# A change to a kernel

A Trainium2 kernel in raw Bass. Each change is traced through the code before it is run; then its result is given, and at the end why.

## The inputs

The reference program's inputs, by name, type and shape:

~~~text
L0_attn_x: float32 [8, 512, 512]
L0_attn_Wq: float32 [512, 1024]
L0_attn_Wk: float32 [512, 256]
L0_attn_Wv: float32 [512, 256]
L0_attn_Wo: float32 [1024, 512]
L0_attn_lambda_q1: float32 [32]
L0_attn_lambda_k1: float32 [32]
L0_attn_lambda_q2: float32 [32]
L0_attn_lambda_k2: float32 [32]
L0_attn_gn_w: float32 [1024]
L0_attn_gn_b: float32 [1024]
L0_ffn_gate_w: float32 [8, 512]
L0_ffn_w_gate: float32 [8, 512, 352]
L0_ffn_w_up: float32 [8, 512, 352]
L0_ffn_w_down: float32 [8, 352, 512]
~~~

## The kernel

This version passes the check below. Parts that the changes do not touch are left out, as marked.

~~~python
from contextlib import ExitStack
import math
import numpy as np
import concourse.bass as bass
from concourse import mybir
F32 = mybir.dt.float32
F32R = mybir.dt.float32r
BF16 = mybir.dt.bfloat16
I32 = mybir.dt.int32
U32 = mybir.dt.uint32
ALU = mybir.AluOpType
ACT = mybir.ActivationFunctionType
AX = mybir.AxisListType.X
P = 128
B, T, D = 8, 512, 512
H, KV, DH = 16, 4, 32
HD = 2 * DH
RK = H // KV
NT = T // P
DC = D // P
FC = H * HD // P
E, TOPK, I = 8, 2, 352
N = B * T
R = N + P
MT = (TOPK * N + E * (P - 1)) // P + 1
# ... lines 26 to 31 left out
UNITS = [(0, (0, 1)), (0, (2, 3)), (1, (0, 1)), (1, (2, 3))] + [(i, (h,)) for i in (2, 3) for h in range(RK)]
NU = len(UNITS)
UB = NU * KV
assert UB % 6 == 0
LAG_T, LAG_V = 3, 4
SEQ = [("q", 2), ("q", 3), ("k", 1), ("q", 4), ("q", 5), ("q", 6), ("q", 7), ("k", 0), ("q", 0), ("q", 1), ("v", 0), ("v", 1)]
PER = len(SEQ)
# ... lines 39 to 47 stand in the diff
for _i in range(NT):
    for _q in range(4):
        TAIL_PE[OP0 + 4 * _i + _q] = [("oproj", _i, _q)]
for _i in range(NT):
    TAIL_PE[OP0 + 19 + _i] = [("xT", _i)]
TAIL_PE[OP0 + 23] = [("logits", 0, 0)]
TAIL_PE[OP0 + 24] = [("logits", 0, 1)]
TAIL_PE[OP0 + 26] = [("rank", 0)]
TAIL_ORDER = [("ctxT", c) for c in range(FC)] + [("gn", 0)] + [("oproj", i) for i in range(NT)] \
    + [("xT", i) for i in range(NT)] + [("logits", 0), ("rank", 0)]
TAIL_N = len(TAIL_ORDER)
def layer_kernel(nc, x, xT_d, wT_d, wv_d, wo_d, lam_d, gnw_d, gnb_d, gate_d, wg_d, wu_d, wd_d,
                 rope_d, ident_d, identb_d, maskb_d, tri_d, avg_d, small_d, plan_d, out):
    x1_dram = nc.dram_tensor("x1_rows", [N, D], F32, kind="Internal").ap()
    xs_dram = nc.dram_tensor("expert_in_rows", [E * R, D], F32, kind="Internal").ap()
    ys_dram = nc.dram_tensor("expert_out_rows", [MT * P, D], F32, kind="Internal").ap()
    wsplit_dram = nc.dram_tensor("wqk_split", [P, NGRP, DC, 2, P], F32, kind="Internal").ap()
    xint_dram = nc.dram_tensor("xT_rows", [P, B, DC, T], F32, kind="Internal").ap()
# ... lines 66 to 96 left out
def attention_block(nc, x, xT_d, wT_d, wv_d, wo_d, lam_d, gnw_d, gnb_d, gate_d, rope_d,
                    ident_d, identb_d, maskb_d, tri_d, avg_d, small_d, x1_dram, xs_dram, wsplit_dram, xint_dram,
                    ident, ones, slots, wts, msum):
    with ExitStack() as ctx:
        def sb(name, shape, dt=F32):
            return ctx.enter_context(nc.sbuf_tensor(name, shape, dt))
        def pb(name, shape, dt=F32):
            return ctx.enter_context(nc.psum_tensor(name, shape, dt))
        def sem(name):
            return ctx.enter_context(nc.semaphore(name))
        wqk = [sb(f"wqk{r}", [P, DC, 2, P], F32R) for r in range(2)]
        wv = sb("wv", [P, DC, 2, KV * HD], F32R)
        wo = sb("wo", [P, FC, D])
        gate = sb("gate", [P, DC, E])
        rope_t = sb("rope_t", [P, 4, T])
# ... lines 112 to 118 left out
        lam_in = sb("lam_in", [P, 4, DH])
        lam_pr = sb("lam_pr", [P, 2, DH])
        lam_s = sb("lam_s", [P, 2])
        lam_e = sb("lam_e", [P, 2])
        neg_lam = sb("neg_lam", [P, 1])
        eps_t = sb("eps_t", [P, 1])
# ... lines 125 to 130 stand in the diff
        kT = [sb(f"kT{r}", [P, 2, T], F32R) for r in range(KV)]
        vnext = sb("vnext", [P, NT, KV * HD])
        vals = [sb(f"vals{r}", [P, NT, HD]) for r in range(KV)]
        neg_max = [sb(f"neg_max{r}", [P, 4]) for r in range(3)]
        sums = [sb(f"sums{r}", [P, NT, 2, RK]) for r in range(2)]
        rsum = [sb(f"rsum{r}", [P, NT, 2, RK]) for r in range(2)]
        rho = [sb(f"rho{r}", [P, NT, RK]) for r in range(2)]
        expd = [sb(f"expd{r}", [P, 1024]) for r in range(3)]
        mixed = [sb(f"mixed{r}", [P, 512]) for r in range(3)]
        probsT = [sb(f"probsT{r}", [P, 512]) for r in range(2)]
        ctxn = sb("ctxn", [P, NT, H * HD])
        ctxT = sb("ctxT", [P, FC, T])
# ... lines 143 to 152 left out
        x1 = sb("x1", [P, NT, D])
# ... lines 154 to 165 left out
        pr = sb("pr", [P, 2, NT, E])
        slotf = sb("slotf", [P, TOPK, NT])
        dl = sb("dl", [P, NT])
        ed = sb("ed", [P, NT])
# ... lines 170 to 176 stand in the diff
        lam_step = sem("lam_step")
        lam_exp = sem("lam_exp")
        lam_ready = sem("lam_ready")
        xT_in = sem("xT_in")
# ... lines 181 to 184 left out
        wh_ready = sem("wh_ready")
        wl_ready = sem("wl_ready")
        wsplit_early = sem("wsplit_early")
        wsplit_stored = sem("wsplit_stored")
# ... lines 189 to 195 stand in the diff
        lo_done = sem("lo_done")
        stacked = [sem(f"stacked{r}") for r in range(2)]
        scores_ready = sem("scores_ready")
        max_ready = sem("max_ready")
# ... lines 200 to 205 left out
        ctx_full = sem("ctx_full")
        ctx_scaled = sem("ctx_scaled")
# ... lines 208 to 224 left out
        scattered = sem("scattered")
# ... lines 226 to 228 left out
        def apart(e):
            e.sem_inc(waited, 1)
        def at_least(e, s, v):
            if not isinstance(v, int) or v > 0:
                e.wait_ge(s, v)
# ... lines 234 to 246 left out
        def fill_no(b, idx):
            return LEAD + PER * b + idx + 1
        def group_no(b, idx):
            return LEAD - 2 + NGRP * b + idx
        def half(b, idx):
            return (LEAD - 2 + idx) % 2
# ... lines 253 to 258 left out
        def tail_bank_free(e, b, *task):
            n = TAIL_ORDER.index(task)
            if n == 0:
                return
            before = TAIL_ORDER[n - 1]
            if before in ACT_TAIL:
                e.wait_ge(tail_act, b * len(ACT_TAIL) + ACT_TAIL.index(before) + 1)
            else:
                e.wait_ge(tail_dve, b * len(DVE_TAIL) + DVE_TAIL.index(before) + 1)
        def batches(eng, body, end):
            body(0, True, False)
            with eng.Fori(1, B - 1) as b:
                body(b, False, False)
            body(B - 1, False, True)
            end(B)
        def steps(b, first, last):
            for s in range(UB):
                yield s, s // NU, b * UB + s
        def lagged(b, s, lag, first):
# ... lines 278 to 286 stand in the diff
            sp.dma_start(x1[:], xT_d[:, 0]).then_inc(xT_in, 16)
            for i in range(3):
                sp.dma_start(raw_group(i), wT_d[:, i]).then_inc(wraw_in[min(i, 1)], 16)
            for dst, src in ((rope_t[:], rope_d), (lam_in[:], lam_d.unsqueeze(0).broadcast_to([P, 4, DH])),
                             (ident[:], ident_d), (identb[:], identb_d), (maskb[:], maskb_d)):
                sp.dma_start(dst, src).then_inc(consts_in, 16)
            sp.dma_start(raw_v, wv_d).then_inc(wraw_in[2], 16)
            for i in range(3, NGRP):
                sp.dma_start(raw_group(i), wT_d[:, i]).then_inc(wraw_in[3], 16)
# ... lines 296 to 301 stand in the diff
                for side, done in ((0, hi_done), (1, lo_done)):
                    sp.wait_ge(done, n + 1)
                    apart(sp)
                    for r in range(4):
                        if kind == "q":
# ... lines 307 to 311 left out
                        for k in blocks:
                            sp.dma_start(dst[k * DH:(k + 1) * DH, :].bitcast(F32),
                                         parts[r2][r * DH:(r + 1) * DH, side, :].bitcast(F32)).then_inc(stacked[r2], 16)
            for i, g in enumerate(HEAD[:LEAD - 2]):
                sp.wait_ge(wl_ready, i + 1)
# ... lines 317 to 322 stand in the diff
                sp.dma_start(wsplit_dram[:, SEQ.index(g)], HOME[g].bitcast(F32)).then_inc(wsplit_stored, 16)
            for b in range(1, B):
                sp.dma_start(xint_dram[:, b], xT_d[:, b]).then_inc(xint_in, 16)
            sp.wait_ge(wsplit_early, 16 * 2)
            sp.wait_ge(wsplit_stored, 16 * 8)
            def load_x(b):
                at_least(sp, x1_stored, 16 * b)
                apart(sp)
                at_least(sp, scattered, 16 * NT * TOPK * b)
                apart(sp)
                sp.dma_start(x1[:], x[b].rearrange("(i p) d -> p i d", p=P)).then_inc(x_in, 16)
            def store_x1(b):
                sp.wait_ge(x1_ready, NT * (b + 1))
                apart(sp)
                sp.dma_start(x1_dram[bass.ds(b * T, T), :].rearrange("(i p) d -> p i d", p=P), x1[:]) \
# ... lines 338 to 348 stand in the diff
                            sp.wait_ge(xint_in, 16 * (B - 1))
# ... lines 350 to 355 stand in the diff
                if not first:
                    store_x1(b - 1)
            def end(b):
                load_x(b - 1)
                store_x1(b - 1)
                sp.wait_ge(x1_stored, 16 * b)
# ... lines 362 to 424 stand in the diff
                if part == 0:
                    at_least(pe, prep_out, count - 1)
                if kind == "v":
                    here = slice((2 * j + part) * P, (2 * j + part + 1) * P)
                    o = prep[:, part * KV * HD:(part + 1) * KV * HD]
                    for c in range(DC):
                        nc.tensor.matmul(o, xh[:, c, here], wv[:, c, 0, :], start=(c == 0), stop=False)
                        nc.tensor.matmul(o, xh[:, c, here], wv[:, c, 1, :], start=False, stop=False)
                        mm = nc.tensor.matmul(o, xl[:, c, here], wv[:, c, 0, :], start=False, stop=(c == DC - 1))
                else:
                    for c in range(2 * part, 2 * part + 2):
                        nc.tensor.matmul(prep[:], w[:, c, 0, :], xh[:, c, :], start=(c == 0), stop=False)
                        nc.tensor.matmul(prep[:], w[:, c, 0, :], xl[:, c, :], start=False, stop=False)
                        mm = nc.tensor.matmul(prep[:], w[:, c, 1, :], xh[:, c, :], start=False, stop=(c == DC - 1))
                if part == 1:
                    mm.then_inc(prep_full, 1)
            def scores(b, s, u, kv):
                i, heads = UNITS[s % NU]
                if s % NU == 0:
                    idx = (-1, 1, 4, 6)[kv]
                    for k in (idx, idx - 1):
                        pe.wait_ge(stacked[half(b, k)], stack_total(b, k))
                at_least(pe, exp_done, u - 1)
                slot, w = (256, 256) if i < 2 else (512, P * (i + 1))
                for a, h in enumerate(heads):
                    for c in range(2):
                        o = (2 * a + c) * slot
                        nc.tensor.matmul(S[s % 2][:, o:o + w], qT[kv % 2][:, 2 * h + c, i * P:(i + 1) * P],
                                         kT[kv][:, c, 0:w], start=True, stop=False)
                        mm = nc.tensor.matmul(S[s % 2][:, o + i * P:o + (i + 1) * P], identb[:], maskb[:],
                                              start=False, stop=True)
                mm.then_inc(scores_ready, 1)
            def transposes(sl, u):
                i, heads = UNITS[sl % NU]
                pe.wait_ge(mix_ready, u + 1)
                at_least(pe, pT_out, u)
                for a in range(len(heads)):
                    for j in range(i + 1):
                        o = (a * (i + 1) + j) * P
                        mm = nc.tensor.transpose(PTp[:, o:o + P], mixed[sl % 3][:, a * 256 + j * P:a * 256 + (j + 1) * P],
                                                 ident[:])
                mm.then_inc(pT_full, 1)
            def values(sl, u):
                i, heads = UNITS[sl % NU]
                kv = sl // NU
                pe.wait_ge(pT_out, u + 1)
# ... lines 471 to 481 stand in the diff
                local = (sl // NU) * NT + UNITS[sl % NU][0]
                if isinstance(u, int):
                    return (u // UB) * KV * NT + local
                return batch_of(u, sl) * (KV * NT) + local
            batch_reg = [0]
            def batch_of(u, sl):
                return batch_reg[0] if sl < UB - LAG_V else batch_reg[0] - 1
            def tail_task(b, task):
                kind = task[0]
                if kind == "ctxT":
                    c = task[1]
                    if c % (FC // KV) == 0:
                        pe.wait_ge(ctx_scaled, (b * KV + c // (FC // KV) + 1) * NT)
                    tail_bank_free(pe, b, *task)
                    for i in range(NT):
                        mm = nc.tensor.transpose(tail[:, i * P:(i + 1) * P], ctxn[:, i, c * P:(c + 1) * P], ident[:])
                    mm.then_inc(tail_full, 1)
                elif kind == "gn":
                    pe.wait_ge(st_ready, b + 1)
                    tail_bank_free(pe, b, *task)
                    nc.tensor.matmul(tail[:, 0:2 * FC], avg[:], st2[:].rearrange("p c s -> p (c s)"),
                                     start=True, stop=True).then_inc(tail_full, 1)
                elif kind == "oproj":
# ... lines 505 to 508 left out
                    for c in range(2 * q, 2 * q + 2):
                        mm = nc.tensor.matmul(tail[:], ctxT[:, c, i * P:(i + 1) * P], wo[:, c, :],
                                              start=(c == 0), stop=(c == FC - 1))
                    if q == 3:
                        mm.then_inc(tail_full, 1)
                elif kind == "xT":
# ... lines 515 to 517 left out
                    for c in range(DC):
                        mm = nc.tensor.transpose(tail[:, c * P:(c + 1) * P], x1[:, i, c * P:(c + 1) * P], ident[:])
                    mm.then_inc(tail_full, 1)
                elif kind == "logits":
                    if task[2] == 0:
                        tail_bank_free(pe, b, "logits", 0)
                    for i in range(2 * task[2], 2 * task[2] + 2):
                        for c in range(DC):
                            mm = nc.tensor.matmul(tail[:, i * E:(i + 1) * E], ctxT[:, i, c * P:(c + 1) * P],
                                                  gate[:, c, :], start=(c == 0), stop=(c == DC - 1))
                    if task[2] == 1:
                        mm.then_inc(tail_full, 1)
                else:
                    pe.wait_ge(member_ready, b + 1)
                    tail_bank_free(pe, b, *task)
                    for i in range(NT):
# ... lines 534 to 537 left out
                        mm = nc.tensor.matmul(o, tri[:], member[:, i, :], start=False, stop=True)
                    mm.then_inc(tail_full, 1)
            def body(b, first, last):
                batch_reg[0] = b
                for s, kv, u in steps(b, first, last):
# ... lines 543 to 553 stand in the diff
                            pe.wait_ge(w_in[idx % 2], 16 * (b * (NGRP // 2) + idx // 2))
                        fill_part(*SEQ[idx], 0, wqk[idx % 2][:], fill_no(b, idx))
                    if not first:
                        for task in TAIL_PE.get(s, []):
                            tail_task(b - 1, task)
            def end(b):
                batch_reg[0] = b
                for s in range(LAG_V):
                    if s < LAG_T:
                        transposes(*lagged(b, s, LAG_T, False))
                    values(*lagged(b, s, LAG_V, False))
                for s in sorted(TAIL_PE):
                    for task in TAIL_PE[s]:
                        tail_task(b - 1, task)
            pe.wait_ge(xl_ready, 1)
            for i, (kind, j) in enumerate(HEAD):
                pe.wait_ge(wl_ready, min(i, LEAD - 2) + 1)
                for part in range(2):
                    fill_part(kind, j, part, HOME.get((kind, j)), i + 1)
# ... lines 573 to 575 left out
            batches(nc.tensor, body, end)
        @block.scalar
        def _(act):
            def take_v(j, count, before):
                act.wait_ge(prep_full, count)
                at_least(act, vals_ready, before)
                nc.scalar.activation(vnext[:, 2 * j:2 * j + 2, :].rearrange("p t f -> p (t f)"), prep[:], ACT.Copy) \
                  .then_inc(prep_out, 1)
            def exps(s, u):
                i, heads = UNITS[s % NU]
                kv = s // NU
# ... lines 587 to 596 left out
            def take_probsT(sl, u):
# ... lines 598 to 601 left out
                nc.scalar.activation(probsT[sl % 2][:, 0:w], PTp[:, 0:w], ACT.Copy).then_inc(pT_out, 1)
            def tail_task(b, task):
                kind = task[0]
                if kind == "ctxT":
                    c = task[1]
                    act.wait_ge(tail_full, tail_count(b, *task))
                    nc.scalar.activation(ctxT[:, c, :], tail[:], ACT.Copy).then_inc(tail_act, 1)
                elif kind == "xT":
                    act.wait_ge(tail_full, tail_count(b, *task))
                    nc.scalar.activation(ctxT[:, task[1], :], tail[:], ACT.Copy).then_inc(tail_act, 1)
                elif kind == "gn":
                    act.wait_ge(gvar_ready, b + 1)
                    nc.scalar.activation(gsd[:], gvar[:], ACT.Sqrt, bias=eps_t[:, 0:1]).then_inc(gsd_ready, 1)
                elif kind == "ln":
                    act.wait_ge(mv_ready, b + 1)
                    nc.scalar.activation(xsd[:], mv[:, :, 1], ACT.Sqrt, bias=eps_t[:, 0:1]).then_inc(xsd_ready, 1)
                elif kind == "wt":
                    act.wait_ge(dl_ready, b + 1)
                    nc.scalar.activation(ed[:], dl[:], ACT.Exp).then_inc(ed_ready, 1)
# ... lines 621 to 623 left out
            mine = {s: list(v) for s, v in TAIL_PE.items()}
# ... lines 625 to 628 left out
            def body(b, first, last):
                for s, kv, u in steps(b, first, last):
                    if lagged(b, s, LAG_T, first):
                        take_probsT(*lagged(b, s, LAG_T, first))
# ... lines 633 to 639 stand in the diff
                        for task in mine.get(s, []):
                            tail_task(b - 1, task)
            def end(b):
                for s in range(LAG_T):
                    take_probsT(*lagged(b, s, LAG_T, False))
                for s in sorted(mine):
                    for task in mine[s]:
                        tail_task(b - 1, task)
            round_x(0, x1[:])
            for i, g in enumerate(WORDER):
                act.wait_ge(wraw_in[(0, 1, 1, 2)[i] if i < 4 else 3], 16 * ((1, 2, 2, 1)[i] if i < 4 else 7))
                if g == "v":
                    nc.scalar.activation(wv[:, :, 0, :], raw_v, ACT.Copy).then_inc(wh_ready, 1)
                    continue
# ... lines 654 to 660 left out
            nc.scalar.activation(lam_e[:], lam_s[:], ACT.Exp).then_inc(lam_exp, 1)
            batches(nc.scalar, body, end)
        @block.vector
        def _(dve):
# ... lines 665 to 676 stand in the diff
                dve.wait_ge(scores_ready, u + 1)
                slot, w, k = (256 if i < 2 else 512), P * (i + 1), 2 * len(heads)
                v = S[s % 2][:, 0:k * slot].rearrange("p (k w) -> p k w", w=slot)[:, :, 0:w]
                nc.vector.tensor_reduce(neg_max[s % 3][:, 0:k], v, AX, ALU.max, negate=True).then_inc(max_ready, 1)
            def inverse_sums(sl, u):
                i, heads = UNITS[sl % NU]
                kv = sl // NU
                h0, nh = heads[0], len(heads)
                dve.wait_ge(exp_done, u + 1)
                L, Q = sums[kv % 2], rsum[kv % 2]
                nc.vector.reciprocal(Q[:, i, :, h0:h0 + nh], L[:, i, :, h0:h0 + nh]).then_inc(rsum_step, 1)
            def ratios(sl, u):
                i, heads = UNITS[sl % NU]
                kv = sl // NU
                h0, nh = heads[0], len(heads)
                L, Q, rr = sums[kv % 2], rsum[kv % 2], rho[kv % 2]
                dve.wait_ge(rsum_step, u + 1)
                nc.vector.scalar_tensor_tensor(out=rr[:, i, h0:h0 + nh], in0=L[:, i, 0, h0:h0 + nh],
                                               scalar=neg_lam[:, 0:1], in1=Q[:, i, 1, h0:h0 + nh],
                                               op0=ALU.mult, op1=ALU.mult).then_inc(rho_step, 1)
            def mix(sl, u):
                i, heads = UNITS[sl % NU]
                rr = rho[sl // NU % 2]
                slot, w = (256 if i < 2 else 512), P * (i + 1)
                dve.wait_ge(rho_step, u + 1)
                at_least(dve, pT_full, u - 2)
                for a, h in enumerate(heads):
                    e1 = expd[sl % 3][:, 2 * a * slot:2 * a * slot + w]
                    e2 = expd[sl % 3][:, (2 * a + 1) * slot:(2 * a + 1) * slot + w]
                    ins = nc.vector.scalar_tensor_tensor(out=mixed[sl % 3][:, a * 256:a * 256 + w], in0=e2,
                                                         scalar=rr[:, i, h:h + 1], in1=e1, op0=ALU.mult, op1=ALU.add)
                ins.then_inc(mix_ready, 1)
            def scale_out(b, sl, u):
                i, heads = UNITS[sl % NU]
                kv = sl // NU
                if heads[-1] != RK - 1:
                    return
                dve.wait_ge(ctx_full, u + 1)
# ... lines 715 to 721 stand in the diff
            def link(b, ins):
                links[0] += 1
                ins.then_inc(t_step, 1)
                dve.wait_ge(t_step, b * LINKS + links[0])
            def tail_work(b, what, j):
                if what == "bn":
                    dve.wait_ge(tail_act, b * len(ACT_TAIL) + j + 1)
                    ins = nc.vector.bn_stats(out=bn[:, j, :], in_=ctxT[:, j, :])
                    if j == FC - 1:
                        link(b, ins)
                        apart(dve)
                elif what == "gstats":
# ... lines 734 to 737 left out
                    link(b, nc.vector.tensor_tensor(st2[:, :, 1], st[:, :, 0], st[:, :, 0], ALU.mult))
# ... lines 739 to 759 left out
                elif what == "resid":
# ... lines 761 to 763 left out
                    nc.vector.tensor_tensor(x1[:, j, :], tail[:], x1[:, j, :], ALU.add).then_inc(tail_dve, 1)
# ... lines 765 to 770 left out
                elif what == "ln":
# ... lines 772 to 774 left out
                    nc.vector.tensor_scalar(x1[:, j, :], x1[:, j, :], mv[:, j, 0:1], xrs[:, j:j + 1],
                                            ALU.subtract, ALU.mult).then_inc(x1_ready, 1)
# ... lines 777 to 795 left out
                elif what == "slots":
# ... lines 797 to 811 left out
                    nc.vector.tensor_tensor(wts[:, here, 1], ed[:], wts[:, here, 0], ALU.mult)
            mine = {c + 4: [("bn", c)] for c in range(FC)}
            mine[11] = mine.get(11, []) + [("gstats", 0)]
# ... lines 815 to 823 left out
            mine[OP0 + 26] = [("slots", 0)]
            def body(b, first, last):
                links[0] = 0
                for s, kv, u in steps(b, first, last):
# ... lines 828 to 834 stand in the diff
                        inverse_sums(*lagged(b, s, 1, first))
                    if lagged(b, s, 2, first):
# ... lines 837 to 843 stand in the diff
                        low_x(b + 1, xl[:].bitcast(F32))
                    if not first:
                        for what, j in mine.get(s, []):
                            tail_work(b - 1, what, j)
            def end(b):
                links[0] = 0
                inverse_sums(*lagged(b, 0, 1, False))
                mix(*lagged(b, 0, 2, False))
                ratios(*lagged(b, 0, 1, False))
                mix(*lagged(b, 1, 2, False))
                for s in range(LAG_V + 1):
                    scale_out(b - 1, *lagged(b, s, LAG_V + 1, False))
                for s in sorted(mine):
                    for what, j in mine[s]:
                        tail_work(b - 1, what, j)
                assert links[0] == LINKS, links[0]
# ... lines 860 to 884 left out
            nc.vector.tensor_tensor(lam_pr[:], lv[:, :, 0], lv[:, :, 1], ALU.mult).then_inc(lam_step, 1)
# ... lines 886 to 894 left out
        def sb(name, shape, dt=F32):
            return ctx.enter_context(nc.sbuf_tensor(name, shape, dt))
        def sem(name):
            return ctx.enter_context(nc.semaphore(name))
# ... lines 899 to 983 left out
def expert_block(nc, wgu, wd, ew_in, load_weights, xs_dram, ys_dram, x1_dram, x_early, x_early_in, ident, exp_tab, row_tab):
    with ExitStack() as ctx:
        def sb(name, shape, dt=F32):
            return ctx.enter_context(nc.sbuf_tensor(name, shape, dt))
        def pb(name, shape):
            return ctx.enter_context(nc.psum_tensor(name, shape, F32))
        def sem(name):
            return ctx.enter_context(nc.semaphore(name))
# ... lines 992 to 1002 left out
        Y = [pb(f"Y{r}", [P, 512]) for r in range(2)]
# ... lines 1004 to 1018 left out
        def _(sp):
            def load(k, r, wait):
# ... lines 1021 to 1023 left out
                sp.dma_start(xin[r][:], xs_dram[bass.ds(row, P), :]).then_inc(rows_in[r], 16)
# ... lines 1025 to 1031 left out
            with nc.sync.Fori(E - 1, E - 1 + EARLY) as m:
# ... lines 1033 to 1035 left out
                sp.dma_start(x_early[:, bass.ds(t, 1), :].rearrange("p a d -> p (a d)"),
                             x1_dram[bass.ds(t * P, P), :]).then_inc(x_early_in, 16)
# ... lines 1038 to 1041 left out
        def _(act):
# ... lines 1043 to 1052 left out
            def store(k, r):
                act.wait_ge(y_out, k + 1)
                act.dma_start(ys_dram[bass.ds(k * P, P), :], yo[r][:]).then_inc(y_stored[r], 16)
# ... lines 1056 to 1078 left out
        def _(pe):
            def expert(k):
                return nc.tensor.value_load(exp_tab[0:1, bass.ds(k, 1)], min_val=0, max_val=E - 1)
            def x_transpose(k, r):
                pe.wait_ge(rows_in[r], fills(k, r))
                if not (isinstance(k, int) and k == 0):
                    pe.wait_ge(xT_out, k)
                for c in range(DC):
                    mm = nc.tensor.transpose(xTp[:, c * P:(c + 1) * P], xin[r][:, c * P:(c + 1) * P], ident[:])
                mm.then_inc(xT_full, 1)
            def fills(k, r):
                return 16 * (k // 2 + 1) if isinstance(k, int) else (k - r) * 8 + 16
            def gate_up(k, r, half, e):
# ... lines 1092 to 1097 left out
                for c in range(DC):
                    mm = nc.tensor.matmul(ps[:, 0:I], xinT[r][:, c * P:(c + 1) * P],
                                          wgu[:, bass.ds(e * (DC * GU) + (c * GU + half * I), I)],
                                          start=(c == 0), stop=(c == DC - 1))
                mm.then_inc((g_full, gu_full)[half], 1)
            def h_transpose(k, r):
# ... lines 1104 to 1106 left out
                for n, (o, w) in enumerate(IC):
                    mm = nc.tensor.transpose(hTp[0:w, n * P:(n + 1) * P], hid[r][:, o:o + w], ident[:])
                mm.then_inc(hT_full, 1)
            def down(k, r, e):
# ... lines 1111 to 1113 left out
                for n, (o, w) in enumerate(IC):
                    mm = nc.tensor.matmul(Y[r][:], hidT[r][0:w, n * P:(n + 1) * P],
                                          wd[0:w, bass.ds(e * (len(IC) * D) + n * D, D)],
                                          start=(n == 0), stop=(n == len(IC) - 1))
                mm.then_inc(y_full, 1)
# ... lines 1119 to 1142 left out
        def _(dve):
            def hidden(k, r):
# ... lines 1145 to 1148 left out
                nc.vector.tensor_tensor(hid[r][:], U[r][:, 0:I], sg[r][:], ALU.mult).then_inc(hid_ready, 1)
# ... lines 1150 to 1156 left out
            def take_y(k, r):
                dve.wait_ge(y_full, k + 1)
                if not (isinstance(k, int) and k < 2):
                    dve.wait_ge(y_stored[r], 16 * (k // 2) if isinstance(k, int) else (k - r) * 8)
# ... lines 1161 to 1176 left out
def combine_block(nc, x1_dram, ys_dram, slots, wts, x_early, x_early_in, out):
    NTT = N // P
    with ExitStack() as ctx:
        def sb(name, shape, dt=F32):
            return ctx.enter_context(nc.sbuf_tensor(name, shape, dt))
        def sem(name):
            return ctx.enter_context(nc.semaphore(name))
# ... lines 1184 to 1187 left out
        idx = [sb(f"cidx{r}", [P, TOPK], U32) for r in range(G)]
# ... lines 1189 to 1208 left out
        def apart(e):
            e.sem_inc(waited, 1)
# ... lines 1211 to 1214 left out
        def _(sp):
            with nc.sync.Fori(1, rounds) as m:
                for r in range(G):
                    t = m * G + r
                    sp.wait_ge(idx_ready, t + 1)
                    sp.dma_start(x_late[:, bass.ds(t - G, 1), :].rearrange("p a d -> p (a d)"),
                                 x1_dram[bass.ds(t * P, P), :]).then_inc(x_in[r], 16)
# ... lines 1222 to 1241 left out
        def _(act):
# ... lines 1243 to 1245 left out
            def normalise(t, r):
# ... lines 1247 to 1250 left out
                act.dma_start(out_f[bass.ds(t * P, P), :], res[r][:]).then_inc(stored[r], 16)
# ... lines 1252 to 1265 left out
        def _(dve):
# ... lines 1267 to 1269 left out
            def add_first(m, r):
# ... lines 1271 to 1278 left out
                nc.vector.scalar_tensor_tensor(out=res[r][:], in0=ya[r][:, 0, :], scalar=weights(t)[:, 0:1], in1=xr,
                                               op0=ALU.mult, op1=ALU.add).then_inc(first_added, 1)
            def add_second(t, r):
                dve.wait_ge(first_added, t + 1)
                nc.vector.scalar_tensor_tensor(out=res[r][:], in0=ya[r][:, 1, :], scalar=weights(t)[:, 1:2],
                                               in1=res[r][:], op0=ALU.mult, op1=ALU.add).then_inc(summed, 1)
# ... lines 1285 to 1294 left out
            def offset(t, r):
                dve.wait_ge(rs_ready, t + 1)
                nc.vector.scalar_tensor_tensor(out=nb[r][:], in0=mv[r][:, 0:1], scalar=-1.0, in1=rs[r][:],
                                               op0=ALU.mult, op1=ALU.mult).then_inc(nb_ready, 1)
# ... lines 1299 to 1320 left out
def kernel(L0_attn_x, L0_attn_Wq, L0_attn_Wk, L0_attn_Wv, L0_attn_Wo, L0_attn_lambda_q1, L0_attn_lambda_k1,
# ... lines 1322 to 1326 left out
    def c(a):
        return np.ascontiguousarray(np.asarray(a))
    x = c(L0_attn_x)
    Wq, Wk = (c(a).reshape(DC, P, -1, P).transpose(1, 2, 0, 3) for a in (L0_attn_Wq, L0_attn_Wk))
    arrays = {
        "x": x,
        "xT": c(x.reshape(B, T, DC, P).transpose(3, 0, 2, 1)),
        "wT": c(np.stack([(Wq if g[0] == "q" else Wk)[:, g[1]] for g in HEAD[:3] + SEQ[:7]], axis=1)),
        "wv": c(c(L0_attn_Wv).reshape(DC, P, KV * HD).transpose(1, 0, 2)),
        "wo": c(c(L0_attn_Wo).reshape(FC, P, D).transpose(1, 0, 2)),
        "lam": c(np.stack([c(L0_attn_lambda_q1), c(L0_attn_lambda_k1), c(L0_attn_lambda_q2), c(L0_attn_lambda_k2)])),
        "gnw": c(c(L0_attn_gn_w).reshape(FC, P).T),
        "gnb": c(c(L0_attn_gn_b).reshape(FC, P).T),
        "gate": c(c(L0_ffn_gate_w).T.reshape(DC, P, E).transpose(1, 0, 2)),
        "wg": c(L0_ffn_w_gate),
        "wu": c(L0_ffn_w_up),
        "wd": c(L0_ffn_w_down),
    }
# ... lines 1345 to 1351 stand in the diff
    eye = np.eye(P, dtype=np.float32)
    arrays["ident"] = eye
    arrays["identb"] = eye.astype(ml_dtypes.bfloat16)
    arrays["maskb"] = np.where(np.arange(P)[None, :] > np.arange(P)[:, None], NEG, 0.0).astype(ml_dtypes.bfloat16)
    arrays["tri"] = (np.arange(P)[:, None] < np.arange(P)[None, :]).astype(np.float32)
    same = np.arange(P)[:, None] // HD == np.arange(P)[None, :] // HD
    arrays["avg"] = (same / HD).astype(np.float32)
    en = np.arange(E, dtype=np.float32)
    arrays["small"] = c(np.broadcast_to(np.stack([en, en * R])[None, :, None, :], (P, 2, NT, E)))
    region = en[None, :] * R + np.arange(P, dtype=np.float32)[:, None]
    incl = (np.arange(E)[None, :] <= np.arange(E)[:, None]).astype(np.float32).reshape(1, -1)
    kio = np.repeat(np.arange(MT, dtype=np.float32), E).reshape(1, -1)
    rest = np.concatenate([np.zeros((1, E), np.float32), incl, kio, kio], axis=1)
    arrays["plan"] = c(np.concatenate([region, np.broadcast_to(rest, (P, rest.shape[1]))], axis=1).astype(np.float32))
    nc = _bacc.Bacc("TRN2", target_bir_lowering=False, num_devices=1)
    names = ["x", "xT", "wT", "wv", "wo", "lam", "gnw", "gnb", "gate", "wg", "wu", "wd", "rope",
             "ident", "identb", "maskb", "tri", "avg", "small", "plan"]
    args = [nc.dram_tensor(f"in_{n}", arrays[n].shape, mybir.dt.from_np(arrays[n].dtype), kind="ExternalInput").ap()
# ... lines 1370 to 1374 left out
~~~

## The check

Each version is built for the chip and then run in the instruction-level simulator with its race detector on. The run must end, and the outputs must be finite and agree with the reference within bounds. A version can fail by a data race, a semaphore race, a deadlock, NaN or inf, wrong values, a read of memory that it has not written, or a refusal by the build. The simulator fills memory that was never written with NaN and refuses most reads of bytes that still belong to an earlier tile. The race detector takes semaphore waits and drains, with what follows from them, as order. Queue order serves between TensorE's matmuls and transposes, except in the row-tile case below; on another engine it does not order a compute instruction's write after an earlier compute instruction's read, whatever the distance. It also counts as data races, when nothing orders them, two engines on one PSUM bank and 32-partition quadrant, reads included; two matmuls from different row tiles of one tiling mode into one bank and quadrant; and two Pool instructions in which different Q7 cores both read or both write the same 16 partitions, the cores being counted from each operand's start partition. A wait on an engine's compute instruction covers its earlier compute instructions. Most reads of SBUF or PSUM bytes last written under another tensor's name are refused, padding included.

## Change 1, to the kernel above

~~~diff
--- before.py
+++ after.py
@@ -39,9 +39,10 @@
 NGRP = PER - 2
 HEAD = [("k", 0), ("q", 0), ("q", 1), ("v", 0), ("v", 1)]
 LEAD = len(HEAD)
-STARTS = {0: {1: 0, 4: 1}, 1: {0: 2, 2: 3, 4: 4}, 2: {0: 5, 2: 6}, 3: {0: 7, 2: 8, 4: 9, 6: 10, 8: 11}}
+STARTS = {0: 0, 4: 1, 8: 2, 12: 3, 16: 4, 24: 5, 27: 6, 33: 7, 36: 8, 39: 9, 42: 10, 44: 11}
+THIS_BATCH = 7
 GROUP_BYTES = 256
-X_ROUND, X_LOW = 2 * NU + 7, 2 * NU + 8
+X_ROUND, X_LOW = 31, 32
 TAIL_PE = {c + 3: [("ctxT", c)] for c in range(FC)}
 TAIL_PE[13] = [("gn", 0)]
 OP0 = 20
@@ -125,6 +126,7 @@
         xh = sb("xh", [P, DC, T], F32R)
         xl = sb("xl", [P, DC, T], F32R)
         turned = sb("turned", [P, T])
+        crossed = sb("crossed", [P, T])
         swapped = sb("swapped", [P, T])
         parts = [sb(f"parts{r}", [P, 2, T], F32R) for r in range(2)]
         qT = [sb(f"qT{r}", [P, 2 * RK, T], F32R) for r in range(2)]
@@ -170,7 +172,8 @@
         ed1 = sb("ed1", [P, NT])
         S = [pb(f"S{r}", [P, 1024]) for r in range(2)]
         PTp = pb("PTp", [P, 512])
-        O = pb("O", [P, RK, HD])
+        Ob = pb("O", [P, 2, RK, HD])
+        O = [Ob[:, r] for r in range(2)]
         prep = pb("prep", [P, 512])
         tail = pb("tail", [P, 512])
         consts_in = sem("consts_in")
@@ -189,7 +192,7 @@
         w_in = [sem(f"wqk_in{r}") for r in range(2)]
         prep_full = sem("prep_full")
         prep_out = sem("prep_out")
-        rope_step = sem("rope_step")
+        swapped_in = sem("swapped_in")
         rope_done = sem("rope_done")
         vals_ready = sem("vals_ready")
         hi_done = sem("hi_done")
@@ -278,9 +281,9 @@
             if first and s < lag:
                 return None
             return (s - lag) % UB, b * UB + s - lag
-        def fills(s, kv, last, lag):
-            for start, idx in STARTS[kv].items():
-                if start == s % NU - lag and not (last and kv == KV - 1):
+        def fills(s, last, lag):
+            for start, idx in STARTS.items():
+                if start == s - lag and not (last and idx >= THIS_BATCH):
                     yield idx
         @block.sync
         def _(sp):
@@ -296,6 +299,11 @@
             for dst, src in ((avg[:], avg_d), (tri[:], tri_d), (gnw[:], gnw_d), (gnb[:], gnb_d), (small[:], small_d),
                              (gate[:], gate_d), (wo[:], wo_d)):
                 sp.dma_start(dst, src).then_inc(consts_in, 16)
+            def swap(n, fill):
+                sp.wait_ge(prep_out, fill)
+                apart(sp)
+                for k in range(2):
+                    sp.dma_start(swapped[k:P:2, :], crossed[1 - k:P:2, :]).then_inc(swapped_in, 16)
             def spread(b, idx, kind, j, n, r2, free):
                 at_least(sp, scores_ready, free)
                 apart(sp)
@@ -317,6 +325,7 @@
                 sp.dma_start(wsplit_dram[:, SEQ.index(g)], HOME[g].bitcast(F32)) \
                   .then_inc(wsplit_early if i < 2 else wsplit_stored, 16)
             for i, (kind, j) in enumerate(HEAD[:LEAD - 2]):
+                swap(i, i + 1)
                 spread(0, i, kind, j, i, i % 2, 0)
             for g in SEQ[:7]:
                 sp.wait_ge(wl_ready, WORDER.index(g) + 1)
@@ -338,11 +347,11 @@
                   .then_inc(x1_stored, 16)
             def body(b, first, last):
                 for idx, (kind, j) in enumerate(SEQ[:NGRP]):
-                    if last and idx >= 7:
+                    if last and idx >= THIS_BATCH:
                         continue
                     sp.wait_ge(prep_full, fill_no(b, idx))
                     apart(sp)
-                    if not (last and idx + 2 >= 7):
+                    if not (last and idx + 2 >= THIS_BATCH):
                         sp.dma_start(wqk[idx % 2][:].bitcast(F32), wsplit_dram[:, (idx + 2) % NGRP]).then_inc(w_in[idx % 2], 16)
                     if idx == 6 and not last:
                         if first:
@@ -350,6 +359,7 @@
                         sp.dma_start(xl[:].bitcast(F32), xint_dram[:, b + 1]).then_inc(xT_in, 16)
                     kv_of = 0 if idx < 2 else 1 if idx < 5 else 2 if idx < 7 else 3
                     free = (b * KV + kv_of) * NU if kind == "q" else (b * KV + (0 if j == 1 else 2)) * NU
+                    swap(group_no(b, idx), fill_no(b, idx))
                     spread(b, idx, kind, j, group_no(b, idx), half(b, idx), free)
                     if idx == 1 and not first:
                         load_x(b - 1)
@@ -362,63 +372,71 @@
             batches(nc.sync, body, end)
         @block.gpsimd
         def _(pool):
-            def rope(n, fill, kind):
-                sin = rope_t[:, 1 if kind == "q" else 3, :]
-                pool.wait_ge(prep_out, fill)
-                nc.gpsimd.tensor_tensor(swapped[:], swapped[:], sin, ALU.mult).then_inc(rope_step, 1)
-                pool.wait_ge(rope_step, n + 1)
+            def take_vals(n, kv):
+                if not (isinstance(n, int) and n < KV):
+                    pool.wait_ge(ctx_full, (n - KV + 1) * NU)
+                apart(pool)
+                nc.gpsimd.tensor_copy(vals[kv][:], vnext[:, :, kv * HD:(kv + 1) * HD]).then_inc(vals_ready, 1)
+            def add_swapped(n):
+                pool.wait_ge(swapped_in, 32 * (n + 1))
                 nc.gpsimd.tensor_tensor(turned[:], turned[:], swapped[:], ALU.add).then_inc(rope_done, 1)
             def low_part(n, r2):
                 pool.wait_ge(hi_done, n + 1)
                 nc.gpsimd.tensor_tensor(parts[r2][:, 1, :], turned[:], parts[r2][:, 0, :].bitcast(F32),
                                         ALU.subtract).then_inc(lo_done, 1)
-            def take_vals(n, kv):
-                if not (isinstance(n, int) and n < KV):
-                    pool.wait_ge(ctx_full, (n - KV + 1) * NU)
-                apart(pool)
-                nc.gpsimd.tensor_copy(vals[kv][:], vnext[:, :, kv * HD:(kv + 1) * HD]).then_inc(vals_ready, 1)
-            def scatter(b):
-                for i in range(NT):
-                    for k in range(TOPK):
-                        nc.gpsimd.indirect_dma_start(
-                            xs_dram, bass.IndirectOffsetOnAxis(ap=idx[:, i, k:k + 1], axis=0), x1[:, i, :], None,
-                        ).then_inc(scattered, 16)
             idx = sb("idx", [P, NT, TOPK], U32)
             idx_copied = sem("idx_copied")
-            def body(b, first, last):
-                for idx, (kind, j) in enumerate(SEQ[:NGRP]):
-                    if last and idx >= 7:
-                        continue
-                    n = group_no(b, idx)
-                    rope(n, fill_no(b, idx), kind)
-                    low_part(n, half(b, idx))
-                    if idx == 0 and not first:
-                        take_vals(b * KV + KV - 1, KV - 1)
-                if not last:
-                    pool.wait_ge(prep_out, fill_no(b, PER - 1))
-                    for kv in range(KV - 1):
-                        take_vals((b + 1) * KV + kv, kv)
-                if not first:
-                    send(b - 1)
-            def send(b):
+            def take_slots(b):
                 pool.wait_ge(slots_ready, b + 1)
                 apart(pool)
                 nc.gpsimd.tensor_copy(idx[:], slots[:, bass.ds(b * NT, NT), :]).then_inc(idx_copied, 1)
                 pool.wait_ge(idx_copied, b + 1)
                 pool.wait_ge(x1_ready, NT * (b + 1))
                 apart(pool)
-                scatter(b)
+            def scatter(i, k):
+                nc.gpsimd.indirect_dma_start(
+                    xs_dram, bass.IndirectOffsetOnAxis(ap=idx[:, i, k:k + 1], axis=0), x1[:, i, :], None,
+                ).then_inc(scattered, 16)
+            def body(b, first, second, last):
+                for s, kv, u in steps(b, first, last):
+                    for idx in fills(s, last, 2):
+                        if SEQ[idx][0] != "v":
+                            add_swapped(group_no(b, idx))
+                    for idx in fills(s, last, 3):
+                        if SEQ[idx][0] != "v":
+                            low_part(group_no(b, idx), half(b, idx))
+                    if not first and not second:
+                        if s == 0:
+                            take_slots(b - 2)
+                        if s < NT * TOPK:
+                            scatter(s // TOPK, s % TOPK)
+                    if s == LAG_V + 1 and not first:
+                        take_vals(b * KV + KV - 1, KV - 1)
+                    if s >= UB - 2 and not last:
+                        pool.wait_ge(prep_out, fill_no(b, PER - 1))
+                        for k in range(KV - 1):
+                            if s == UB - 2 + k // 2:
+                                take_vals((b + 1) * KV + k, k)
             def end(b):
-                send(b - 1)
+                for n in (b - 2, b - 1):
+                    take_slots(n)
+                    for i in range(NT):
+                        for k in range(TOPK):
+                            scatter(i, k)
                 pool.wait_ge(scattered, 16 * b * NT * TOPK)
             pool.wait_ge(consts_in, 16 * NCONST)
             for i in range(LEAD - 2):
-                rope(i, i + 1, HEAD[i][0])
+                add_swapped(i)
                 low_part(i, i % 2)
             pool.wait_ge(prep_out, LEAD)
             for kv in range(KV):
                 take_vals(kv, kv)
-            batches(nc.gpsimd, body, end)
+            body(0, True, False, False)
+            body(1, False, True, False)
+            with nc.gpsimd.Fori(2, B - 1) as b:
+                body(b, False, False, False)
+            body(B - 1, False, False, True)
+            end(B)
         @block.tensor
         def _(pe):
             def fill_part(kind, j, part, w, count):
@@ -471,11 +489,11 @@
                 if sl % NU == 0:
                     pe.wait_ge(vals_ready, batch_reg[0] * KV + kv + 1)
                 if heads[0] == 0:
-                    at_least(pe, ctx_scaled, tiles_before(sl, u))
+                    at_least(pe, ctx_scaled, tiles_before(sl, u) - 1)
                 for a, h in enumerate(heads):
                     for j in range(i + 1):
                         o = (a * (i + 1) + j) * P
-                        mm = nc.tensor.matmul(O[:, h, :], probsT[sl % 2][:, o:o + P], vals[kv][:, j, :],
+                        mm = nc.tensor.matmul(O[i % 2][:, h, :], probsT[sl % 2][:, o:o + P], vals[kv][:, j, :],
                                               start=(j == 0), stop=(j == i))
                 mm.then_inc(ctx_full, 1)
             def tiles_before(sl, u):
@@ -543,11 +561,11 @@
                     scores(b, s, u, kv)
                     if lagged(b, s, LAG_T, first):
                         transposes(*lagged(b, s, LAG_T, first))
-                    for idx in fills(s, kv, last, 1):
+                    for idx in fills(s, last, 1):
                         fill_part(*SEQ[idx], 1, wqk[idx % 2][:], fill_no(b, idx))
                     if lagged(b, s, LAG_V, first):
                         values(*lagged(b, s, LAG_V, first))
-                    for idx in fills(s, kv, last, 0):
+                    for idx in fills(s, last, 0):
                         if idx == 7:
                             pe.wait_ge(xl_ready, b + 2)
                         if SEQ[idx][0] != "v" and not (first and idx < 2):
@@ -633,7 +651,7 @@
                     exps(s, u)
                     if s == X_ROUND and not last:
                         round_x(b + 1, xl[:].bitcast(F32))
-                    for idx in fills(s, kv, last, 1):
+                    for idx in fills(s, last, 1):
                         if SEQ[idx][0] == "v":
                             take_v(SEQ[idx][1], fill_no(b, idx), (b + 1) * KV)
                     if not first:
@@ -665,12 +683,13 @@
             def rotate(n, fill, kind):
                 dve.wait_ge(prep_full, fill)
                 at_least(dve, lo_done, n)
-                cos = rope_t[:, 0 if kind == "q" else 2, :]
-                nc.vector.tensor_tensor(turned[:], prep[:], cos, ALU.mult)
-                nc.vector.stream_shuffle(swapped[:], prep[:], [i ^ 1 for i in range(32)]).then_inc(prep_out, 1)
-            def high_part(n, r2, before):
+                cos, sin = (0, 1) if kind == "q" else (2, 3)
+                nc.vector.tensor_tensor(turned[:], prep[:], rope_t[:, cos, :], ALU.mult)
+                nc.vector.tensor_tensor(crossed[:], prep[:], rope_t[:, sin, :], ALU.mult).then_inc(prep_out, 1)
+            def high_part(n, r2, total):
+                at_least(dve, stacked[r2], total)
+                apart(dve)
                 dve.wait_ge(rope_done, n + 1)
-                at_least(dve, stacked[r2], before)
                 nc.vector.tensor_copy(parts[r2][:, 0, :], turned[:]).then_inc(hi_done, 1)
             def maxes(s, u):
                 i, heads = UNITS[s % NU]
@@ -715,7 +734,7 @@
                 if i == 0 and not (isinstance(b, int) and b == 0):
                     dve.wait_ge(tail_full, tail_count(b - 1, "ctxT", (kv + 1) * (FC // KV) - 1))
                 nc.vector.tensor_tensor(ctxn[:, i, kv * RK * HD:(kv + 1) * RK * HD].rearrange("p (h d) -> p h d", h=RK),
-                                        O[:], rsum[kv % 2][:, i, 0, :].unsqueeze(2).broadcast_to([P, RK, HD]),
+                                        O[i % 2], rsum[kv % 2][:, i, 0, :].unsqueeze(2).broadcast_to([P, RK, HD]),
                                         ALU.mult).then_inc(ctx_scaled, 1)
             links = [0]
             LINKS = 21
@@ -828,7 +847,7 @@
                     if lagged(b, s, LAG_V + 1, first):
                         scale_out(b if s > LAG_V else b - 1, *lagged(b, s, LAG_V + 1, first))
                     maxes(s, u)
-                    for idx in fills(s, kv, last, 3):
+                    for idx in fills(s, last, 3):
                         if SEQ[idx][0] != "v":
                             high_part(group_no(b, idx), half(b, idx), stack_total(b, idx) - GROUP_BYTES)
                     if lagged(b, s, 1, first):
@@ -837,7 +856,7 @@
                         mix(*lagged(b, s, 2, first))
                     if lagged(b, s, 1, first):
                         ratios(*lagged(b, s, 1, first))
-                    for idx in fills(s, kv, last, 1):
+                    for idx in fills(s, last, 1):
                         if SEQ[idx][0] != "v":
                             rotate(group_no(b, idx), fill_no(b, idx), SEQ[idx][0])
                     if s == X_LOW and not last:
@@ -1345,7 +1364,7 @@
     inv = (np.float32(1.0) / np.power(np.float32(10000.0), np.arange(0, DH, 2, dtype=np.float32) / np.float32(DH))).astype(np.float32)
     fr = (np.arange(T, dtype=np.float32)[:, None] * inv[None, :]).astype(np.float32)
     ang = np.repeat(fr.astype(np.float64).T, 2, axis=0)
-    sign = np.where(np.arange(DH) % 2 == 0, -1.0, 1.0)[:, None]
+    sign = np.where(np.arange(DH) % 2 == 0, 1.0, -1.0)[:, None]
     cs, sn = np.cos(ang), sign * np.sin(ang)
     tables = np.stack([cs / math.sqrt(DH), sn / math.sqrt(DH), cs, sn], axis=1)
     arrays["rope"] = c(np.tile(tables, (P // DH, 1, 1)).astype(np.float32))
~~~

### Trace

1. Hunks in order.
 - `STARTS` is flattened to one dict over s; `THIS_BATCH = 7`; `X_ROUND, X_LOW = 31, 32`.
 - New SBUF `crossed` [P, 512] F32, 2 KiB per partition.
 - PSUM `O` becomes `Ob` [P, 2, RK, HD] with two views `O[0]`, `O[1]`.
 - Semaphore `rope_step` becomes `swapped_in`.
 - `fills` loses its kv argument.
 - SP gains `swap` (two DMAs, +32 on `swapped_in`), called before each `spread`.
 - Pool is rewritten: `add_swapped`, `low_part`, `take_vals`, `take_slots` and scatters are placed by step, the scatters one batch later.
 - PE: `values` waits for `tiles_before - 1` and writes `O[i % 2]`.
 - ACT: only the `fills` call changes. DVE: `rotate` writes `turned` and `crossed`; `high_part` gains `apart`; `scale_out` reads `O[i % 2]`.
 - The sign of the sine table flips.

2. Rotation values. The old sum at partition p was x[p]·cos + x[p^1]·sin'[p], negative for even p. The new code forms `crossed[q] = x[q]·sin'[q]`, and `sp.dma_start(swapped[k:P:2, :], crossed[1 - k:P:2, :])` moves q = p^1 to p. For even p the source is odd, where the new sign is -1. `np.repeat(..., 2)` gives both rows of a pair one angle. The values agree.

3. Can `swap(n)` overwrite bytes still in use? The DMA waits `prep_out >= fill`, which follows `rotate(n)`, and that has `at_least(dve, lo_done, n)`. `lo_done` n follows low_part n-1, which follows hi_done, rope_done, and `pool.wait_ge(swapped_in, 32 * n)`. So the previous DMAs and the Pool reads of `swapped` and `turned` are over before `crossed` and `turned` are rewritten. Both DMAs reach their full 16 before the pair for n+1 is issued, so the wait for 32·(n+1) can only be met by complete transfers, as the Trainium skill's DMA page requires of a shared semaphore. `sp.wait_ge(prep_out, fill)` orders the write of `crossed` before its read. Closed.

4. Step schedule. For idx 0 (start 0): PE parts at s = 0 and 1, rotate at 1, Pool add at 2, high at 3 on DVE, low at 3 on Pool. For idx 6: 27, 28, 28, 29, 30. Scores of kv 3 start at s = 36 and need idx 6 and 5, which is in time. For kv 1 at s = 12, idx 1 has its high part at 7. For kv 2 at 24, idx 4 has it at 19. Idx 7 at 33 waits `xl_ready`, after round at 31 and low at 32; SP loads xl after `prep_full` of idx 6 at s = 28, before `swap(6)`. Idx 8 and 9 spread after 36 scores (`kv_of` 3), available at s = 35. No cyclic wait appears in the printed lines.

5. Scatters one batch late. In batch b (b >= 2) Pool runs `take_slots(b - 2)` at s = 0 and scatters at s = 0 to 7. SP's `load_x(b - 1)` after idx 1 waits `scattered >= 16*8*(b - 1)`, that is batches 0 to b-2. For b = 2 that is 128, reached at s = 7. Pool's add for idx 1 at s = 6 needs `swap`, which SP issues before `load_x`, so SP is not stuck ahead of it. At the end, `load_x(7)` waits for batches 0 to 6; `for n in (b - 2, b - 1)` scatters batch 6 first, then 7. Closed. The loop name `idx` in Pool's `body` is local to that function; `scatter` still closes over the tensor.

6. `take_vals`. At s = 46 and 47, kv 0, 1 and 2 of the next batch wait for `ctx_full` (4b+k+1)·12, then copy; kv 3 follows at s = 5 of the next batch, waiting for 48·b contexts, whose last `values` runs at PE s = 3. `take_v` waits `vals_ready >= (b + 1) * KV` before overwriting `vnext`. Increment order 0, 1, 2, 3 is unchanged. Closed.

7. The two views of O. `Ob` is 2·4·64 = 512 fp32 = 2 KiB per partition. The PSUM sum is S 2×4 KiB, PTp 2, O 2, prep 2, tail 2: 16 KiB, exactly eight banks. `O[0]` is bytes 0 to 1023 of one bank and `O[1]` bytes 1024 to 2047 of the same bank. Are PE writes to one half ordered against DVE reads of the other?

8. The old wait was `at_least(pe, ctx_scaled, tiles_before(sl, u))`: every earlier tile read out before the next began. The new one is `tiles_before(sl, u) - 1`. First tile change, batch 0: unit 1 is tile 0 heads (2, 3); unit 2 is tile 1 heads (0, 1). For sl = 2, tiles_before = 1, so the argument is 0 and `at_least` emits no wait. `values(2)` runs on PE at s = 6 and writes `O[1]`. `scale_out` for sl = 1 runs on DVE at s = 6 and reads `O[0]`, after `ctx_full >= 2`.

9. Does another wait order them? PE at s = 6 passes these:
 - `scores(6)`: `exp_done >= 5`, so exps of unit 4, whose maxes are DVE s = 4.
 - `transposes(3)`: `mix_ready >= 4`; `mix(3)` is at DVE s = 5, ahead of `scale_out` at s = 6.
 - `values(2)`: `pT_out >= 3`, an ACT copy whose source needed mix of unit 2, at DVE s = 4.
 - A fill part: idx 1 has parts at s = 4 and 5, none at 6.
 - Tail tasks: none in the first batch.
 All of these lie before the DVE read. In the other direction, `scale_out` waits only `ctx_full >= 2`, which `values(1)` meets at PE s = 5; nothing holds DVE until `values(2)` is complete. The two are unordered.

10. Does splitting by halves excuse it? The Trainium skill's PSUM page says that TensorE writes against VectorE reads collide per bank and 32-partition quadrant, also at disjoint columns. Both accesses cover all 128 partitions, hence all four quadrants. The check counts exactly this pair. The same pattern repeats at later tiles: sl = 4 (tile 2) waits `ctx_scaled >= 1`, leaving the read of tile 1 free to overlap the write of `O[0]`. The finding rests on absent ordering, not on unlucky timing.

11. Remaining places. `high_part` keeps both waits. `Ob[:, r]` is an ordinary view; the matmul output `O[i % 2][:, h, :]` has 64 columns inside one bank. A new tile's `start` clears has_written bits in the bank, but tile i-1 is already complete, so its data stay. The SBUF total cannot be formed, because declarations are left out; growth is 2 KiB. DVE and ACT prologue lines are left out as well.

12. Weighing. The swap path, late scatters and new schedule close by their waits. The double-buffered `O` does not: it gives two addresses but one bank, and the relaxed wait removes the only order between PE's write and DVE's read. It is met at the first change of tile in batch 0, before any output value matters. The forecast is a data race of the PSUM bank kind.

Verdict before the run: it fails with a data race (chance of passing: 4 in 100).

### Result

The version failed with a data race.

~~~text
PsumBankConflict: PSUM bank conflict (core 0): DVE READ(O) and the earlier PE WRITE(O) both use PSUM bank 5, partitions 0-31, and nothing orders them: the earlier instruction is PE instruction #172 and engine DVE is only synchronized with PE instructions through #160.
Prior Instruction I-1703 :  PE Matmult out=[dt.float32@O_set+320:[[512, 128], [1, 64]]] in=[dt.float32@vals0_set+64:[[256, 128], [1, 64]], dt.float32@probsT0_set+384:[[512, 128], [1, 128]]] start_tensor_calc=False stop_tensor_calc=True tile_size=(128, 128) tile_position=(0, 0)  update:S[ctx_full]++1
Current Instruction I-6668 : DVE TensorTensor wait:S[ctx_full]>=2 out=[dt.float32@ctxn_set:[[4096, 128], [1, 256]]] in=[dt.float32@O_set:[[512, 128], [1, 256]], dt.float32@rsum0_set:[[32, 128], [1, 4], [0, 64]]] op=AluOpType.mult  update:S[ctx_scaled]++1
~~~

## Trying a fix

Steps 8 to 10 found this. PE #172 is `values(2)` writing `O_set+320`, the second half; DVE's `scale_out`, with `ctx_full>=2`, reads the first. Both use bank 5. All eight banks are taken, so the full `tiles_before(sl, u)` wait must return.

~~~diff
--- before.py
+++ after.py
@@ -490,5 +490,5 @@
                     pe.wait_ge(vals_ready, batch_reg[0] * KV + kv + 1)
                 if heads[0] == 0:
-                    at_least(pe, ctx_scaled, tiles_before(sl, u) - 1)
+                    at_least(pe, ctx_scaled, tiles_before(sl, u))
                 for a, h in enumerate(heads):
                     for j in range(i + 1):
~~~

Each tile's first matmul again waits until every earlier tile has been read, and each read waits for its tile's last matmul, so the two views never meet in the bank. At step 6 DVE reads before `maxes`, needing only `values(1)` from PE's step 5, so no cycle forms. No space is added. The remaining risk is a fault in the swap path or late scatters that this message hid; their waits close on recount. Chance of passing: 86 in 100.

The patched version passed the check.

The run confirms that the full `tiles_before(sl, u)` wait removes the conflict and that no second fault showed in the check; the patched version was not run on a chip. The patch cures the fault. It gives up the overlap of one tile's `scale_out` with the next tile's `values`: the two views of `Ob` stay, but no longer buy any. The swap DMAs and late scatters passed only together; no run tested them alone.

## Why change 1 failed

The deciding rule, in the check and on the Trainium skill's PSUM page, is that two engines on one bank and quadrant need an order, even at disjoint columns. In the original kernel the full wait, `tiles_before(sl, u)`, gave that order. A chip would be harmed where the accesses overlap: the skill gives `PSUM_COLLISION`, status 1004 and wrong reads (not run).

The trace in hindsight. The forecast was right. Steps 7 to 10 decided it: the bytes of the two views, the wait that vanishes for sl = 2, the search for another wait, and the disjoint-column rule. The patched version leaves the swap DMAs, the sine sign, the Pool rewrite with late scatters and the new `STARTS` as they were, so its run settles for the check the points closed in steps 2 to 6, taken together. Step 11 left the SBUF total and the prologue open because of left-out lines; the patched version keeps `crossed` and was built and run, so both are settled for the check too.

To carry over. When a PSUM tensor is split into two buffers and a wait is relaxed by one, add up the bytes: halves that share a 2 KiB bank still need an order between the accesses of any two engines in the same quadrant, reads included.
